# Layernorm, windowed rotary attention times SiLU-gated binary-weight FFN, with residual

A Trainium2 kernel in Tile, and a series of changes to it. Each change is traced through the code, then its result is given.

The kernel walks eight batches of 512 rows, and each batch has 32 attention steps of two heads plus one closing step. Within a step TensorE computes scores, VectorE masks them and finds the row extreme, ScalarE takes the exponential, and the previous step's probabilities are transposed and multiplied by the values. Between these parts the loop runs units from `fillers`, which hold the current batch's FFN and the next batch's `prepare`, and one unit per step from `late`, which holds `finish` and `combine`. Constants and weights stay in `const`, per-batch activations sit in `seq`, `once` and `hpool`, and the `raw` pool of byte weights is closed before `probs` and `hpool` open. Dependences between tiles and the release of slots order the engines, and `combine` multiplies attention by the gate, adds `x` and stores the result.

## The reference

~~~python
import numpy as np
import jax
import jax.numpy as jnp
def _softmax(x, axis=-1):
    return jax.nn.softmax(x, axis=axis)
def _gelu(x):
    return jax.nn.gelu(x, approximate=True)
def _silu(x):
    return jax.nn.silu(x)
def _sigmoid(x):
    return jax.nn.sigmoid(x)
def _layernorm(x, axis=-1, eps=1e-05):
    m = jnp.mean(x, axis=axis, keepdims=True)
    v = jnp.var(x, axis=axis, keepdims=True)
    return (x - m) / jnp.sqrt(v + eps)
def _scatter_add(tgt, idx, src, axis=0):
    return tgt.at[idx].add(src)
def _segment_sum(src, seg, n):
    return jax.ops.segment_sum(src, seg, n)
kernel_name = 'mk_recurrent_d1_jaxref_r4_19e06c'
def setup_inputs(seed: int=0):
    np.random.seed(seed)
    _w = jnp.asarray
    def _L0_attn_setup():
        import jax, jax.numpy as jnp
        import numpy as np
        EMBED_DIM = 256
        NUM_HEADS = 16
        CONTEXT = 250
        MAX_PERIOD = 10000.0
        HEAD_DIM = EMBED_DIM // NUM_HEADS
        def _apply_rope(q, k):
            B, H, T, D = q.shape
            ds = jnp.arange(D // 2, dtype=jnp.float32)
            freqs = jnp.exp(ds * (-np.log(MAX_PERIOD) * 2.0 / D))
            ts = jnp.arange(T, dtype=jnp.float32)
            ang = ts[:, None] * freqs[None, :]
            cos = jnp.cos(ang)
            sin = jnp.sin(ang)
            def rot(x):
                xr = x.reshape(B, H, T, D // 2, 2)
                xa, xb = (xr[..., 0], xr[..., 1])
                ya = xa * cos - xb * sin
                yb = xa * sin + xb * cos
                return jnp.stack([ya, yb], axis=-1).reshape(B, H, T, D)
            return (rot(q), rot(k))
        key = jax.random.key(seed)
        k1, k2, k3 = jax.random.split(key, 3)
        B, T = (2, 512)
        query = jax.random.normal(k1, (B, T, EMBED_DIM), jnp.float32)
        in_proj_w = jax.random.normal(k2, (3 * EMBED_DIM, EMBED_DIM), jnp.float32) * EMBED_DIM ** (-0.5)
        out_proj_w = jax.random.normal(k3, (EMBED_DIM, EMBED_DIM), jnp.float32) * EMBED_DIM ** (-0.5)
        return {'query': query, 'in_proj_w': in_proj_w, 'out_proj_w': out_proj_w}
    _L0_attn_in = _L0_attn_setup()
    def _L0_ffn_setup():
        import jax, jax.numpy as jnp
        import numpy as np
        import math
        D_IN = 256
        FEATURES = (1024, 1024, 256)
        BATCH, SEQ = (8, 512)
        def _conn_dense(kernel_bool, x):
            w = jnp.where(kernel_bool, jnp.float32(1.0), jnp.float32(-1.0))
            return x @ w
        key = jax.random.key(seed)
        kx, kk0, kk1, kk2 = jax.random.split(key, 4)
        x = jax.random.normal(kx, (BATCH, SEQ, D_IN), dtype=jnp.float32)
        k0 = jax.random.randint(kk0, (2 * D_IN, FEATURES[0]), 0, 2).astype(jnp.bool_)
        k1 = jax.random.randint(kk1, (FEATURES[0], FEATURES[1]), 0, 2).astype(jnp.bool_)
        k2 = jax.random.randint(kk2, (FEATURES[1], FEATURES[2]), 0, 2).astype(jnp.bool_)
        s0 = jnp.asarray(1.0 / math.sqrt(2 * D_IN), dtype=jnp.float32)
        s1 = jnp.asarray(1.0 / math.sqrt(FEATURES[0]), dtype=jnp.float32)
        s2 = jnp.asarray(1.0 / math.sqrt(FEATURES[1]), dtype=jnp.float32)
        return {'x': x, 'k0': k0, 'k1': k1, 'k2': k2, 's0': s0, 's1': s1, 's2': s2}
    _L0_ffn_in = _L0_ffn_setup()
    _d = {'L0_attn_query': _L0_attn_in['query'], 'L0_attn_in_proj_w': _L0_attn_in['in_proj_w'], 'L0_attn_out_proj_w': _L0_attn_in['out_proj_w'], 'L0_ffn_k0': _L0_ffn_in['k0'], 'L0_ffn_k1': _L0_ffn_in['k1'], 'L0_ffn_k2': _L0_ffn_in['k2'], 'L0_ffn_s0': _L0_ffn_in['s0'], 'L0_ffn_s1': _L0_ffn_in['s1'], 'L0_ffn_s2': _L0_ffn_in['s2']}
    _x0 = _d['L0_attn_query']
    _d['L0_attn_query'] = jax.random.normal(jax.random.fold_in(jax.random.key(seed), 1), (8, 512, 256), dtype=_x0.dtype)
    del _x0
    return _d
def reference(L0_attn_query, L0_attn_in_proj_w, L0_attn_out_proj_w, L0_ffn_k0, L0_ffn_k1, L0_ffn_k2, L0_ffn_s0, L0_ffn_s1, L0_ffn_s2):
    def _L0_attn_ref(query, in_proj_w, out_proj_w):
        import jax, jax.numpy as jnp
        import numpy as np
        EMBED_DIM = 256
        NUM_HEADS = 16
        CONTEXT = 250
        MAX_PERIOD = 10000.0
        HEAD_DIM = EMBED_DIM // NUM_HEADS
        def _apply_rope(q, k):
            B, H, T, D = q.shape
            ds = jnp.arange(D // 2, dtype=jnp.float32)
            freqs = jnp.exp(ds * (-np.log(MAX_PERIOD) * 2.0 / D))
            ts = jnp.arange(T, dtype=jnp.float32)
            ang = ts[:, None] * freqs[None, :]
            cos = jnp.cos(ang)
            sin = jnp.sin(ang)
            def rot(x):
                xr = x.reshape(B, H, T, D // 2, 2)
                xa, xb = (xr[..., 0], xr[..., 1])
                ya = xa * cos - xb * sin
                yb = xa * sin + xb * cos
                return jnp.stack([ya, yb], axis=-1).reshape(B, H, T, D)
            return (rot(q), rot(k))
        B, T, E = query.shape
        H, D = (NUM_HEADS, HEAD_DIM)
        proj = query @ in_proj_w.T
        qkv = proj.reshape(B, T, 3, H, D)
        q = jnp.transpose(qkv[:, :, 0], (0, 2, 1, 3))
        k = jnp.transpose(qkv[:, :, 1], (0, 2, 1, 3))
        v = jnp.transpose(qkv[:, :, 2], (0, 2, 1, 3))
        q, k = _apply_rope(q, k)
        pos = jnp.arange(T)
        delta = pos[:, None] - pos[None, :]
        mask = (delta >= 0) & (delta < CONTEXT)
        scores = jnp.einsum('bhtd,bhsd->bhts', q, k) * D ** (-0.5)
        scores = jnp.where(mask[None, None, :, :], scores, jnp.finfo(scores.dtype).min)
        attn = jax.nn.softmax(scores, axis=-1)
        x = jnp.einsum('bhts,bhsd->bhtd', attn, v)
        x = jnp.transpose(x, (0, 2, 1, 3)).reshape(B, T, E)
        return x @ out_proj_w.T
    def _L0_ffn_ref(x, k0, k1, k2, s0, s1, s2):
        import jax, jax.numpy as jnp
        import numpy as np
        import math
        D_IN = 256
        FEATURES = (1024, 1024, 256)
        BATCH, SEQ = (8, 512)
        def _conn_dense(kernel_bool, x):
            w = jnp.where(kernel_bool, jnp.float32(1.0), jnp.float32(-1.0))
            return x @ w
        h = jnp.concatenate([x, -x], axis=-1)
        h = s0 * _conn_dense(k0, h)
        h = jax.nn.relu(h) * 2
        h = s1 * _conn_dense(k1, h)
        h = jax.nn.relu(h) * 2
        h = s2 * _conn_dense(k2, h)
        return h
    x = L0_attn_query
    xn = _layernorm(x, axis=-1)
    s = _L0_attn_ref(xn, L0_attn_in_proj_w, L0_attn_out_proj_w)
    g = _silu(_L0_ffn_ref(xn, L0_ffn_k0, L0_ffn_k1, L0_ffn_k2, L0_ffn_s0, L0_ffn_s1, L0_ffn_s2))
    x = x + s * g
    return x
~~~

## The kernel

This version passes the check below.

~~~python
from contextlib import ExitStack
import concourse.bass as bass
import concourse.tile as tile
from concourse import mybir
from concourse.bass import ds, ts
from concourse.masks import make_identity
from concourse._compat import with_exitstack
F32 = mybir.dt.float32
U8 = mybir.dt.uint8
AF = mybir.ActivationFunctionType
ALU = mybir.AluOpType
HEADS = 16
CONTEXT = 250
MAX_PERIOD = 10000.0
EPS = 1e-5
MASKED = -1e30
@with_exitstack
def tile_attention_times_gated_ffn(
    ctx: ExitStack,
    tc: tile.TileContext,
    x: bass.AP,
    w_qkv: bass.AP,
    w_o: bass.AP,
    k0: bass.AP,
    k1: bass.AP,
    k2: bass.AP,
    s0: bass.AP,
    s1: bass.AP,
    s2: bass.AP,
    rope: bass.AP,
    out: bass.AP,
):
    nc = tc.nc
    P = 128
    B, T, E = x.shape
    H = HEADS
    D = E // H
    NT = T // P
    EC = E // P
    F0, F1 = k0.shape[1], k1.shape[1]
    NF0, NF1 = F0 // P, F1 // P
    WIN = 3 * P
    assert CONTEXT <= 2 * P and D == 16 and EC == 2 and NT == 4
    const = ctx.enter_context(tc.tile_pool(name="const", bufs=1))
    xpool = ctx.enter_context(tc.tile_pool(name="xpool", bufs=3))
    seq = ctx.enter_context(tc.tile_pool(name="seq", bufs=2))
    once = ctx.enter_context(tc.tile_pool(name="once", bufs=1))
    work = ctx.enter_context(tc.tile_pool(name="work", bufs=2))
    small = ctx.enter_context(tc.tile_pool(name="small", bufs=6))
    PSUM = bass.MemoryType.PSUM
    ps_s = ctx.enter_context(tc.tile_pool(name="ps_s", bufs=2, space=PSUM))
    ps_t = ctx.enter_context(tc.tile_pool(name="ps_t", bufs=2, space=PSUM))
    ps_o = ctx.enter_context(tc.tile_pool(name="ps_o", bufs=2, space=PSUM))
    ps_m = ctx.enter_context(tc.tile_pool(name="ps_m", bufs=2, space=PSUM))
    xs = {}
    def load_x(b):
        xs[b] = xpool.tile([P, NT, E], F32, tag="x", name=f"x_{b}")
        nc.sync.dma_start(xs[b], x[b].rearrange("(t p) e -> p t e", p=P))
    load_x(0)
    wqkv_sb = const.tile([P, EC, 3 * E], F32, name="wqkv_sb")
    nc.scalar.dma_start(wqkv_sb, w_qkv.rearrange("(c p) f -> p c f", p=P))
    rope_sb = const.tile([P, 2, NT, D], F32, name="rope_sb")
    for i in range(2):
        nc.sync.dma_start(rope_sb[:, i], rope[i].rearrange("(t p) d -> p t d", p=P))
    s_sb = const.tile([P, 3], F32, name="s_sb")
    for i, s in enumerate((s0, s1, s2)):
        nc.sync.dma_start(s_sb[:, i : i + 1], s.partition_broadcast(P))
    wo_sb = const.tile([P, EC, E], F32, name="wo_sb")
    nc.scalar.dma_start(wo_sb, w_o.rearrange("(c p) f -> p c f", p=P))
    raw = ctx.enter_context(ExitStack())
    raw_pool = raw.enter_context(tc.tile_pool(name="raw", bufs=1))
    kb0 = raw_pool.tile([P, 2 * EC, F0], U8, name="kb0")
    nc.scalar.dma_start(kb0, k0.rearrange("(c p) f -> p c f", p=P))
    kb1 = raw_pool.tile([P, NF0, F1], U8, name="kb1")
    nc.scalar.dma_start(kb1, k1.rearrange("(c p) f -> p c f", p=P))
    kb2 = raw_pool.tile([P, NF1, E], U8, name="kb2")
    nc.scalar.dma_start(kb2, k2.rearrange("(c p) f -> p c f", p=P))
    load_x(1)
    ident = const.tile([P, P], F32, name="ident")
    make_identity(nc, ident)
    mask = const.tile([P, WIN], F32, name="mask")
    nc.gpsimd.memset(mask, 0.0)
    nc.gpsimd.affine_select(
        out=mask, in_=mask, compare_op=ALU.is_ge, fill=MASKED,
        base=2 * P, pattern=[[-1, WIN]], channel_multiplier=1,
    )
    nc.gpsimd.affine_select(
        out=mask, in_=mask, compare_op=ALU.is_ge, fill=MASKED,
        base=CONTEXT - 1 - 2 * P, pattern=[[1, WIN]], channel_multiplier=-1,
    )
    minus_half = const.tile([P, NT], F32, name="minus_half")
    nc.gpsimd.memset(minus_half, -0.5)
    q_pads, v_pads = [], []
    for i in range(2):
        qp = const.tile([P, 2, E], F32, name=f"q_pad{i}")
        nc.vector.memset(qp, 0.0)
        q_pads.append(qp)
        vp = const.tile([P, NT, H, 2 * D], F32, name=f"v_pad{i}")
        nc.gpsimd.memset(vp, 1.0)
        v_pads.append(vp)
    w0_sb = const.tile([P, EC, F0], F32, name="w0_sb")
    w1_sb = const.tile([P, NF0, F1], F32, name="w1_sb")
    w2_sb = const.tile([P, NF1, E], F32, name="w2_sb")
    scales = const.tile([P, 3], F32, name="scales")
    def make_weights():
        nc.vector.tensor_tensor(w0_sb, kb0[:, :EC, :], kb0[:, EC:, :], ALU.subtract)
        for c in range(NF0):
            nc.gpsimd.tensor_scalar(w1_sb[:, c], kb1[:, c], 2.0, -1.0, ALU.mult, ALU.add)
        nc.gpsimd.tensor_scalar(w2_sb, kb2, 2.0, -1.0, ALU.mult, ALU.add)
        for i, by in enumerate((4.0, 2.0, -1.0)):
            nc.vector.tensor_scalar(
                scales[:, i : i + 1], s_sb[:, i : i + 1], by, None, ALU.mult
            )
    def prepare(b):
        st = {
            "xnT": seq.tile([P, EC, T], F32, tag="xnT", name=f"xnT_{b}"),
            "qT": seq.tile([P, 2, EC, T], F32, tag="qT", name=f"qT_{b}"),
            "kT": seq.tile([P, EC, T], F32, tag="kT", name=f"kT_{b}"),
            "v": v_pads[b % 2],
        }
        mv = small.tile([P, NT, 2], F32, tag="mv", name=f"mv_{b}")
        rstd = small.tile([P, NT], F32, tag="rstd", name=f"rstd_{b}")
        def stats():
            for t in range(NT):
                bn = small.tile([P, 6], F32, tag="bn", name=f"bn_{b}_{t}")
                nc.vector.bn_stats(bn, xs[b][:, t, :])
                nc.vector.bn_aggr(mv[:, t, :], bn)
            nc.vector.tensor_scalar(rstd, mv[:, :, 1], EPS, None, ALU.add)
            nc.gpsimd.tensor_tensor(rstd, rstd, minus_half, ALU.pow)
        def norm(t):
            xn = work.tile([P, E], F32, tag="xn", name=f"xn_{b}_{t}")
            nc.vector.tensor_scalar(
                xn, xs[b][:, t, :], mv[:, t, 0:1], rstd[:, t : t + 1],
                ALU.subtract, ALU.mult,
            )
            pt = ps_m.tile([P, EC, P], F32, tag="mm", name=f"xnT_ps_{b}_{t}")
            for c in range(EC):
                nc.tensor.transpose(pt[:, c, :], xn[:, ts(c, P)], ident)
            nc.scalar.copy(st["xnT"][:, :, ts(t, P)], pt)
        def qkv(t):
            qk = ps_m.tile([P, 2 * H, D], F32, tag="mm", name=f"qk_{b}_{t}")
            v = ps_m.tile([P, H, D], F32, tag="mm", name=f"v_{b}_{t}")
            for po, cols in ((qk, slice(0, 2 * E)), (v, slice(2 * E, 3 * E))):
                for c in range(EC):
                    nc.tensor.matmul(
                        po.rearrange("p h d -> p (h d)"),
                        st["xnT"][:, c, ts(t, P)],
                        wqkv_sb[:, c, cols],
                        start=(c == 0),
                        stop=(c == EC - 1),
                    )
            nc.scalar.copy(st["v"][:, t, :, 0:D], v)
            cos = rope_sb[:, 0, t : t + 1, :].to_broadcast([P, 2 * H, D])
            sin = rope_sb[:, 1, t : t + 1, :].to_broadcast([P, 2 * H, D])
            by_cos = work.tile([P, 2 * H, D], F32, tag="by_cos", name=f"by_cos_{b}_{t}")
            by_sin = work.tile([P, 2 * H, D], F32, tag="by_sin", name=f"by_sin_{b}_{t}")
            nc.vector.tensor_tensor(by_cos, qk, cos, ALU.mult)
            for i in range(2):
                nc.vector.tensor_tensor(
                    by_sin[:, :, i::2], qk[:, :, 1 - i :: 2], sin[:, :, i::2], ALU.mult
                )
            qp = q_pads[t % 2]
            for par in range(2):
                a, s = (
                    z[:, :H].rearrange("p (j two) d -> p j two d", two=2)[:, :, par]
                    for z in (by_cos, by_sin)
                )
                o = qp[:, par].rearrange("p (j two d) -> p j two d", two=2, d=D)
                nc.gpsimd.tensor_tensor(o[:, :, par], a, s, ALU.add)
            k = work.tile([P, H, D], F32, tag="k", name=f"k_{b}_{t}")
            nc.gpsimd.tensor_tensor(k, by_cos[:, H:], by_sin[:, H:], ALU.add)
            st["rot", t] = qp, k.rearrange("p h d -> p (h d)")
        def turn(t):
            qp, k = st.pop(("rot", t))
            pq = ps_m.tile([P, 2, EC, P], F32, tag="mm", name=f"qT_ps_{b}_{t}")
            for par in range(2):
                for c in range(EC):
                    nc.tensor.transpose(pq[:, par, c, :], qp[:, par, ts(c, P)], ident)
            for par in range(2):
                nc.scalar.copy(st["qT"][:, par, :, ts(t, P)], pq[:, par])
            pk = ps_m.tile([P, EC, P], F32, tag="mm", name=f"kT_ps_{b}_{t}")
            for c in range(EC):
                nc.tensor.transpose(pk[:, c, :], k[:, ts(c, P)], ident)
            nc.vector.tensor_copy(st["kT"][:, :, ts(t, P)], pk)
        units = [stats, lambda: norm(0)]
        for t in range(NT):
            if t + 1 < NT:
                units.append(lambda t=t: (norm(t + 1), qkv(t)))
            else:
                units.append(lambda t=t: qkv(t))
            units.append(lambda t=t: turn(t))
        return st, units
    def ffn(b, st):
        gate = once.tile([P, NT, E], F32, tag="gate", name=f"gate_{b}")
        st["gate"] = gate
        h1 = hpool.tile([P, NF0, T], F32, tag="h1", name=f"h1_{b}")
        h2 = hpool.tile([P, NF1, T], F32, tag="h2", name=f"h2_{b}")
        def layer(dst, src, w, nc_in, scale, f):
            ph = ps_m.tile([P, T], F32, tag="mm", name=f"h_ps_{b}_{f}")
            for c in range(nc_in):
                nc.tensor.matmul(
                    ph, w[:, c, ts(f, P)], src[:, c, :],
                    start=(c == 0), stop=(c == nc_in - 1),
                )
            nc.scalar.activation(dst[:, f, :], ph, AF.Relu, scale=scale)
        def last(t):
            pz = ps_m.tile([P, E], F32, tag="mm", name=f"z_ps_{b}_{t}")
            for c in range(NF1):
                nc.tensor.matmul(
                    pz, h2[:, c, ts(t, P)], w2_sb[:, c, :],
                    start=(c == 0), stop=(c == NF1 - 1),
                )
            den = work.tile([P, E], F32, tag="den", name=f"den_{b}_{t}")
            nc.scalar.activation(den, pz, AF.Exp, scale=scales[:, 2:3])
            z = work.tile([P, E], F32, tag="z", name=f"z_{b}_{t}")
            nc.vector.tensor_scalar(z, pz, s_sb[:, 2:3], None, ALU.mult)
            nc.gpsimd.tensor_scalar(den, den, 1.0, None, ALU.add)
            nc.vector.reciprocal(den, den)
            nc.gpsimd.tensor_tensor(gate[:, t, :], z, den, ALU.mult)
        units = []
        for f in range(NF0):
            units.append(
                lambda f=f: layer(h1, st["xnT"], w0_sb, EC, scales[:, 0:1], f)
            )
        for f in range(NF1):
            units.append(lambda f=f: layer(h2, h1, w1_sb, NF0, scales[:, 1:2], f))
        for t in range(NT):
            units.append(lambda t=t: last(t))
        return units
    pairs = [
        (8 * c + 2 * r + par, 8 * c + 2 * (r + 1) + par)
        for c in range(EC)
        for par in range(2)
        for r in (0, 2)
    ]
    def scores(b, st, t, h):
        j0 = max(0, t - 2)
        n = (t + 1 - j0) * P
        par, c, r = h % 2, h // 8, 32 * (h % 8 // 2)
        sc = ps_s.tile([P, WIN], F32, tag="sc", name=f"sc_{b}_{t}_{h}")
        nc.tensor.matmul(
            sc[:, :n],
            st["qT"][r : r + 32, par, c, ts(t, P)],
            st["kT"][r : r + 32, c, ds(j0 * P, n)],
            start=True,
            stop=True,
        )
        neg = probs.tile([P, WIN], F32, tag="neg", name=f"neg_{b}_{t}_{h}")
        low = small.tile([P, 1], F32, tag="low", name=f"low_{b}_{t}_{h}")
        nc.vector.tensor_tensor_reduce(
            out=neg[:, :n], in0=sc[:, :n], in1=mask[:, WIN - n :],
            scale=-(D ** -0.5), scalar=3e38, op0=ALU.add, op1=ALU.min, accum_out=low,
        )
        p = probs.tile([P, WIN], F32, tag="p", name=f"p_{b}_{t}_{h}")
        nc.scalar.activation(p[:, :n], neg[:, :n], AF.Exp, bias=low, scale=-1.0)
        return p
    def values(b, st, t, h, p, po):
        j0 = max(0, t - 2)
        nk = t + 1 - j0
        pt = ps_t.tile([P, 3, P], F32, tag="pt", name=f"pt_{b}_{t}_{h}")
        for j in range(nk):
            nc.tensor.transpose(pt[:, j, :], p[:, ts(j, P)], ident)
        pT = probs.tile([P, 3, P], F32, tag="pT", name=f"pT_{b}_{t}_{h}")
        if h % 4 < 2:
            nc.vector.tensor_copy(pT[:, :nk], pt[:, :nk])
        else:
            nc.scalar.copy(pT[:, :nk], pt[:, :nk])
        i = h % 4
        def weighted():
            for j in range(nk):
                nc.tensor.matmul(
                    po[32 * i : 32 * i + 32, h // 4, :],
                    st["v"][:, j0 + j, h, :],
                    pT[:, j, :],
                    start=(j == 0),
                    stop=(j == nk - 1),
                )
        return weighted
    def finish(b, st, t, po):
        oT = work.tile([P, 4, P], F32, tag="oT", name=f"oT_{b}_{t}")
        nc.scalar.copy(oT, po)
        def normalise():
            pn = ps_m.tile([P, H, 2 * D], F32, tag="mm", name=f"o_ps_{b}_{t}")
            for k in range(4):
                nc.tensor.transpose(
                    pn[:, 4 * k : 4 * k + 4, :].rearrange("p h d -> p (h d)"),
                    oT[:, k, :],
                    ident,
                )
            rs = small.tile([P, H, 1], F32, tag="rs", name=f"rs_{b}_{t}")
            nc.vector.reciprocal(rs, pn[:, :, D : D + 1])
            o = work.tile([P, H, D], F32, tag="o", name=f"o_{b}_{t}")
            nc.vector.tensor_tensor(
                o, pn[:, :, 0:D], rs.to_broadcast([P, H, D]), ALU.mult
            )
            st["o", t] = o.rearrange("p h d -> p (h d)")
        def turn():
            o = st.pop(("o", t))
            pn = ps_m.tile([P, EC, P], F32, tag="mm", name=f"on_ps_{b}_{t}")
            for c in range(EC):
                nc.tensor.transpose(pn[:, c, :], o[:, ts(c, P)], ident)
            onT = work.tile([P, EC, P], F32, tag="onT", name=f"onT_{b}_{t}")
            nc.vector.tensor_copy(onT, pn)
            st["onT", t] = onT
        def project():
            onT = st.pop(("onT", t))
            pp = ps_m.tile([P, E], F32, tag="mm", name=f"att_ps_{b}_{t}")
            for c in range(EC):
                nc.tensor.matmul(
                    pp, onT[:, c, :], wo_sb[:, c, :],
                    start=(c == 0), stop=(c == EC - 1),
                )
            nc.scalar.copy(st["att"][:, t, :], pp)
        return [normalise, turn, project]
    def combine(b, st, t):
        att = st["att"][:, t, :]
        nc.vector.tensor_tensor(att, att, st["gate"][:, t, :], ALU.mult)
        nc.gpsimd.tensor_tensor(att, att, xs[b][:, t, :], ALU.add)
        nc.sync.dma_start(out[b, ts(t, P), :], att)
    st, units = prepare(0)
    for u in units[:2]:
        u()
    make_weights()
    raw.close()
    probs = ctx.enter_context(tc.tile_pool(name="probs", bufs=3))
    hpool = ctx.enter_context(tc.tile_pool(name="hpool", bufs=1))
    for u in units[2:]:
        u()
    late = []
    for b in range(B):
        if b + 2 < B:
            load_x(b + 2)
        st["att"] = once.tile([P, NT, E], F32, tag="att", name=f"att_{b}")
        fillers = ffn(b, st)
        nxt = None
        if b + 1 < B:
            nxt, ahead = prepare(b + 1)
            gap = len(fillers) / len(ahead)
            for i, u in enumerate(ahead):
                fillers.insert(int(i * gap) + i, u)
        steps = [(t, pr) for t in range(NT) for pr in pairs]
        every = len(fillers) / len(steps)
        done = 0
        pending = None
        po = None
        for n, (t, pr) in enumerate(steps + [(None, None)]):
            if t is not None:
                if pr is pairs[0]:
                    po_now = ps_o.tile([P, 4, P], F32, tag="po", name=f"po_{b}_{t}")
                cur = (t, pr, [scores(b, st, t, h) for h in pr], po_now)
            else:
                cur = None
            if pending is not None:
                pt_, ppr, ps, ppo = pending
                weighted = [
                    values(b, st, pt_, h, p, ppo) for h, p in zip(ppr, ps, strict=True)
                ]
            if late:
                late.pop(0)()
            while done < len(fillers) and done < (n + 1) * every:
                fillers[done]()
                done += 1
            if pending is not None:
                for w in weighted:
                    w()
                if ppr is pairs[-1]:
                    late += finish(b, st, pt_, ppo)
            pending = cur
        late += [
            lambda b=b, st=st: [combine(b, st, t) for t in range(NT)]
        ]
        st = nxt
    for u in late:
        u()
def _rope(t, d):
    import numpy as np
    i = np.arange(d // 2, dtype=np.float32)
    freqs = np.exp(i * np.float32(-np.log(MAX_PERIOD) * 2.0 / d)).astype(np.float32)
    ang = np.arange(t, dtype=np.float32)[:, None] * freqs[None, :]
    cos, sin = np.cos(ang), np.sin(ang)
    both = np.stack([cos, cos], -1), np.stack([-sin, sin], -1)
    return np.stack([z.reshape(t, d) for z in both]).astype(np.float32)
def kernel(**inputs):
    import numpy as np
    import concourse.bacc as bacc
    from concourse.bass_utils import run_bass_kernel_spmd
    given = {k: np.asarray(v) for k, v in inputs.items()}
    x = given["L0_attn_query"]
    B, T, E = x.shape
    laid_out = {
        "x": x,
        "w_qkv": given["L0_attn_in_proj_w"].T,
        "w_o": given["L0_attn_out_proj_w"].T,
        "k0": given["L0_ffn_k0"].view(np.uint8),
        "k1": given["L0_ffn_k1"].view(np.uint8),
        "k2": given["L0_ffn_k2"].view(np.uint8),
        "s0": given["L0_ffn_s0"].reshape(1),
        "s1": given["L0_ffn_s1"].reshape(1),
        "s2": given["L0_ffn_s2"].reshape(1),
        "rope": _rope(T, E // HEADS),
    }
    nc = bacc.Bacc("TRN2", target_bir_lowering=False, num_devices=1)
    arrays, args = {}, []
    for name, a in laid_out.items():
        a = np.ascontiguousarray(a)
        arrays[f"in_{name}_dram"] = a
        args.append(
            nc.dram_tensor(
                f"in_{name}_dram", a.shape, mybir.dt.from_np(a.dtype), kind="ExternalInput"
            ).ap()
        )
    args.append(nc.dram_tensor("out_dram", (B, T, E), F32, kind="ExternalOutput").ap())
    with tile.TileContext(nc) as tc:
        tile_attention_times_gated_ffn(tc, *args)
    r = run_bass_kernel_spmd(nc, [arrays], core_ids=[0])
    return r.results[0]["out_dram"]
~~~

## The check

Each version is built for the chip and then run in the instruction-level simulator with its race detector on. The run must end, and the outputs must be finite and agree with the reference within bounds. A version can fail by a data race (a PSUM bank conflict among them), a semaphore race, a deadlock, NaN or inf, wrong values, a read of memory that it has not written, or a refusal by the build. The simulator fills memory that was never written with NaN and refuses most reads of bytes that still belong to an earlier tile. Tile gives a tile its slot at its first write; tiles of one tag take their slots in the order in which the code first writes them, while other ready work may be reordered; a deadlock over slots is found when the kernel is built.

## Change 1, to the kernel above

~~~diff
--- before.py
+++ after.py
@@ -191,7 +191,7 @@
             units.append(lambda t=t: turn(t))
         return st, units
     def ffn(b, st):
-        gate = once.tile([P, NT, E], F32, tag="gate", name=f"gate_{b}")
+        gate = seq.tile([P, NT, E], F32, tag="gate", name=f"gate_{b}")
         st["gate"] = gate
         h1 = hpool.tile([P, NF0, T], F32, tag="h1", name=f"h1_{b}")
         h2 = hpool.tile([P, NF1, T], F32, tag="h2", name=f"h2_{b}")
@@ -204,6 +204,9 @@
                 )
             nc.scalar.activation(dst[:, f, :], ph, AF.Relu, scale=scale)
         def last(t):
+            if t == 0:
+                st["gate"] = once.tile([P, NT, E], F32, tag="gate", name=f"gate_{b}")
+            gate = st["gate"]
             pz = ps_m.tile([P, E], F32, tag="mm", name=f"z_ps_{b}_{t}")
             for c in range(NF1):
                 nc.tensor.matmul(
@@ -304,6 +307,8 @@
             st["onT", t] = onT
         def project():
             onT = st.pop(("onT", t))
+            if t == 0:
+                st["att"] = once.tile([P, NT, E], F32, tag="att", name=f"att_{b}")
             pp = ps_m.tile([P, E], F32, tag="mm", name=f"att_ps_{b}_{t}")
             for c in range(EC):
                 nc.tensor.matmul(
@@ -330,7 +335,6 @@
     for b in range(B):
         if b + 2 < B:
             load_x(b + 2)
-        st["att"] = once.tile([P, NT, E], F32, tag="att", name=f"att_{b}")
         fillers = ffn(b, st)
         nxt = None
         if b + 1 < B:
@@ -391,9 +395,9 @@
         "x": x,
         "w_qkv": given["L0_attn_in_proj_w"].T,
         "w_o": given["L0_attn_out_proj_w"].T,
-        "k0": given["L0_ffn_k0"].view(np.uint8),
-        "k1": given["L0_ffn_k1"].view(np.uint8),
-        "k2": given["L0_ffn_k2"].view(np.uint8),
+        "k0": given["L0_ffn_k0"],
+        "k1": given["L0_ffn_k1"],
+        "k2": given["L0_ffn_k2"],
         "s0": given["L0_ffn_s0"].reshape(1),
         "s1": given["L0_ffn_s1"].reshape(1),
         "s2": given["L0_ffn_s2"].reshape(1),
~~~

The change requests `gate` from `seq`, requests it again from `once` in `last(0)`, moves the request for `att` into `project` at `t == 0`, and passes `k0`, `k1`, `k2` as booleans. Two things are to be checked: whether all pools fit in SBUF with the unwritten `gate` tiles of `seq`, and whether the DMAs into `kb0`, `kb1`, `kb2` keep one-byte values without a cast.

`seq` has `bufs=2`, and a tag asked of a pool reserves one slot per buffer; the first write only decides which tile takes which slot. The added tag `gate` therefore costs `seq` 2 × 4 KiB, although `last(0)` replaces `st["gate"]` before anything is written to it. `seq` comes to 2 × (4 + 8 + 4 + 4) = 40 KiB, while `once` still holds `gate` and `att`, 8 KiB. With `const` at 78.6, `xpool` at 12, `work` at 24 and `small` at 1.1, that is 163.7 KiB. `raw.close()` gives back 14 KiB, and `probs` raises the sum to 177.2. `hpool` needs 32 for `h1` and `h2`, 209.2 in all. The Trainium skill (SBUF — State Buffer) leaves 224 − 16 = 208 KiB usable.

A numpy boolean is one byte holding 0 or 1, the same byte that the `uint8` view named. `kb0`, `kb1` and `kb2` stay `U8` tiles of 4, 8 and 2 KiB, so this place adds nothing to the sum. `hpool` cannot be placed.

Verdict: the build refuses it.

Result: the version was refused by the build.

~~~text
ValueError: Not enough space for pool "hpool" with 32 kb per partition, max_allocated=0 in MemoryType.SB. There was 30.625 kb per partition left
  Pool allocated at kernel.py:331
  line 418, in kernel: tile_attention_times_gated_ffn(tc, *args)
~~~

## Change 2, to the kernel above

~~~diff
--- before.py
+++ after.py
@@ -191,8 +191,6 @@
             units.append(lambda t=t: turn(t))
         return st, units
     def ffn(b, st):
-        gate = once.tile([P, NT, E], F32, tag="gate", name=f"gate_{b}")
-        st["gate"] = gate
         h1 = hpool.tile([P, NF0, T], F32, tag="h1", name=f"h1_{b}")
         h2 = hpool.tile([P, NF1, T], F32, tag="h2", name=f"h2_{b}")
         def layer(dst, src, w, nc_in, scale, f):
@@ -204,6 +202,9 @@
                 )
             nc.scalar.activation(dst[:, f, :], ph, AF.Relu, scale=scale)
         def last(t):
+            if t == 0:
+                st["gate"] = once.tile([P, NT, E], F32, tag="gate", name=f"gate_{b}")
+            gate = st["gate"]
             pz = ps_m.tile([P, E], F32, tag="mm", name=f"z_ps_{b}_{t}")
             for c in range(NF1):
                 nc.tensor.matmul(
@@ -304,6 +305,8 @@
             st["onT", t] = onT
         def project():
             onT = st.pop(("onT", t))
+            if t == 0:
+                st["att"] = once.tile([P, NT, E], F32, tag="att", name=f"att_{b}")
             pp = ps_m.tile([P, E], F32, tag="mm", name=f"att_ps_{b}_{t}")
             for c in range(EC):
                 nc.tensor.matmul(
@@ -330,7 +333,7 @@
     for b in range(B):
         if b + 2 < B:
             load_x(b + 2)
-        st["att"] = once.tile([P, NT, E], F32, tag="att", name=f"att_{b}")
+        st["att"] = seq.tile([P, NT, E], F32, tag="att", name=f"att_{b}")
         fillers = ffn(b, st)
         nxt = None
         if b + 1 < B:
@@ -391,9 +394,9 @@
         "x": x,
         "w_qkv": given["L0_attn_in_proj_w"].T,
         "w_o": given["L0_attn_out_proj_w"].T,
-        "k0": given["L0_ffn_k0"].view(np.uint8),
-        "k1": given["L0_ffn_k1"].view(np.uint8),
-        "k2": given["L0_ffn_k2"].view(np.uint8),
+        "k0": given["L0_ffn_k0"],
+        "k1": given["L0_ffn_k1"],
+        "k2": given["L0_ffn_k2"],
         "s0": given["L0_ffn_s0"].reshape(1),
         "s1": given["L0_ffn_s1"].reshape(1),
         "s2": given["L0_ffn_s2"].reshape(1),
~~~

The change requests `gate` in `last(0)`, requests `att` from `seq` and again from `once` in `project` at `t == 0`, and passes `k0`, `k1`, `k2` as booleans. Two things are to be checked: whether all pools fit in SBUF with the unwritten `att` tiles of `seq`, and whether the DMAs into `kb0`, `kb1`, `kb2` keep one-byte values without a cast.

`st["att"] = seq.tile([P, NT, E], F32, tag="att", name=f"att_{b}")` asks `seq` for a fourth tag. Each of its tiles is 4 × 256 × 4 bytes = 4 KiB, and `bufs=2` reserves two. `project` at `t == 0` puts a tile of `once` into `st["att"]` before any copy into it, so the two slots in `seq` are never written, yet the pool is sized by its tags and counts them.

The pools that stay open are `const` 78.6 KiB, `xpool` 12, `seq` 2 × 20 = 40, `once` 8 for `gate` and `att`, `work` 24 and `small` 1.1, together 163.7. After `raw.close()`, `probs` takes 3 × 4.5 = 13.5, which makes 177.2. `hpool` holds `h1` and `h2` of 16 KiB each, and 209.2 exceeds the 208 KiB usable on trn2.

The booleans are single bytes of 0 or 1, and the `U8` tiles they fill lie in `raw`, already closed by then. They do not enter the sum, and `hpool` finds too little room.

Verdict: the build refuses it.

Result: the version was refused by the build.

~~~text
ValueError: Not enough space for pool "hpool" with 32 kb per partition, max_allocated=0 in MemoryType.SB. There was 30.625 kb per partition left
  Pool allocated at kernel.py:329
  line 417, in kernel: tile_attention_times_gated_ffn(tc, *args)
~~~

## Change 3, to the kernel above

~~~diff
--- before.py
+++ after.py
@@ -191,8 +191,6 @@
             units.append(lambda t=t: turn(t))
         return st, units
     def ffn(b, st):
-        gate = once.tile([P, NT, E], F32, tag="gate", name=f"gate_{b}")
-        st["gate"] = gate
         h1 = hpool.tile([P, NF0, T], F32, tag="h1", name=f"h1_{b}")
         h2 = hpool.tile([P, NF1, T], F32, tag="h2", name=f"h2_{b}")
         def layer(dst, src, w, nc_in, scale, f):
@@ -204,6 +202,9 @@
                 )
             nc.scalar.activation(dst[:, f, :], ph, AF.Relu, scale=scale)
         def last(t):
+            if t == 0:
+                st["gate"] = once.tile([P, NT, E], F32, tag="gate", name=f"gate_{b}")
+            gate = st["gate"]
             pz = ps_m.tile([P, E], F32, tag="mm", name=f"z_ps_{b}_{t}")
             for c in range(NF1):
                 nc.tensor.matmul(
~~~

The change moves the request for `gate` from the start of `ffn` into `last` at `t == 0`, still from `once`, and has each `last(t)` read it from `st`. Two things are to be checked: whether `combine` of one batch reads `gate` before `last(0)` of the next first writes its tile, and whether every `last(t)` and `combine` of a batch finds that batch's `gate` in `st`.

`combine` of batch b enters `late` behind the three units that `finish` returned for t = 3. `late.pop(0)()` runs once per step, ahead of that step's fillers, so in batch b + 1 those units fall at n = 0 to 2 and `combine` at n = 3. The fillers are 20 `ffn` units with 10 `prepare` units, one before every two. `last(0)` is at position 25, reached when 25 < (n + 1) × 30/32, at n = 26. Batch 7 has only the 20, and 16 < (n + 1) × 20/32 gives n = 25. The four reads of `gate` thus precede the gpsimd write that takes the one slot; that write waits for them, and they need nothing behind it.

`st` inside `last` is the parameter of `ffn`, and the `late` lambda binds `st=st`, so `st = nxt` alters neither. `last(0)` stores the tile before `last(1)` to `last(3)` fetch it, and every filler has run by n = 31. `combine` comes after that and finds its own batch's tile.

Verdict: it passes the check.

Result: the version passed the check.

## Change 4, to the kernel above

This one passes the check and is taken as given; a later change starts from it.

~~~diff
--- before.py
+++ after.py
@@ -391,9 +391,9 @@
         "x": x,
         "w_qkv": given["L0_attn_in_proj_w"].T,
         "w_o": given["L0_attn_out_proj_w"].T,
-        "k0": given["L0_ffn_k0"].view(np.uint8),
-        "k1": given["L0_ffn_k1"].view(np.uint8),
-        "k2": given["L0_ffn_k2"].view(np.uint8),
+        "k0": given["L0_ffn_k0"],
+        "k1": given["L0_ffn_k1"],
+        "k2": given["L0_ffn_k2"],
         "s0": given["L0_ffn_s0"].reshape(1),
         "s1": given["L0_ffn_s1"].reshape(1),
         "s2": given["L0_ffn_s2"].reshape(1),
~~~

## Change 5, on top of change 4

~~~diff
--- before.py
+++ after.py
@@ -191,8 +191,6 @@
             units.append(lambda t=t: turn(t))
         return st, units
     def ffn(b, st):
-        gate = once.tile([P, NT, E], F32, tag="gate", name=f"gate_{b}")
-        st["gate"] = gate
         h1 = hpool.tile([P, NF0, T], F32, tag="h1", name=f"h1_{b}")
         h2 = hpool.tile([P, NF1, T], F32, tag="h2", name=f"h2_{b}")
         def layer(dst, src, w, nc_in, scale, f):
@@ -204,6 +202,9 @@
                 )
             nc.scalar.activation(dst[:, f, :], ph, AF.Relu, scale=scale)
         def last(t):
+            if t == 0:
+                st["gate"] = once.tile([P, NT, E], F32, tag="gate", name=f"gate_{b}")
+            gate = st["gate"]
             pz = ps_m.tile([P, E], F32, tag="mm", name=f"z_ps_{b}_{t}")
             for c in range(NF1):
                 nc.tensor.matmul(
@@ -304,6 +305,8 @@
             st["onT", t] = onT
         def project():
             onT = st.pop(("onT", t))
+            if t == 0:
+                st["att"] = once.tile([P, NT, E], F32, tag="att", name=f"att_{b}")
             pp = ps_m.tile([P, E], F32, tag="mm", name=f"att_ps_{b}_{t}")
             for c in range(EC):
                 nc.tensor.matmul(
@@ -330,7 +333,6 @@
     for b in range(B):
         if b + 2 < B:
             load_x(b + 2)
-        st["att"] = once.tile([P, NT, E], F32, tag="att", name=f"att_{b}")
         fillers = ffn(b, st)
         nxt = None
         if b + 1 < B:
~~~

The change moves the requests for `gate` and `att`, both still from `once`, into `last` and `project` respectively, each at `t == 0`. Two things are to be checked: whether `combine` of one batch reads `att` and `gate` before the next batch first writes their single slots, and whether `project(0)` and `last(0)` set both entries of `st` before any other use of them.

`finish` for t = 3 is added at n = 32, and `combine` follows it in `late`; one unit is popped per step, so in the next batch `combine` runs at n = 3. There the first `finish` is added at n = 8, and `project(0)`, its third unit, runs at n = 11. `last(0)` is filler 25 of 30 and runs at n = 26, or filler 16 of 20 in batch 7, at n = 25. The old `att` and `gate` are thus used up in code before either slot is first written again. The new ScalarE copy into `att` waits for the four output DMAs, the gpsimd write of `gate` for four VectorE reads, and none of these depends on the new tiles.

`project` and `combine` alone use `st["att"]`, and `project(0)` at n = 11 precedes `project(1)` at n = 19. `last(0)` runs before the other three `last` units. `finish` and `ffn` hold `st` as a parameter and the lambda binds `st=st`, so each batch keeps its own dictionary, and both entries exist before use.

Verdict: it passes the check.

Result: the version passed the check.

## Change 6, to the kernel above

~~~diff
--- before.py
+++ after.py
@@ -330,7 +330,7 @@
     for b in range(B):
         if b + 2 < B:
             load_x(b + 2)
-        st["att"] = once.tile([P, NT, E], F32, tag="att", name=f"att_{b}")
+        st["att"] = seq.tile([P, NT, E], F32, tag="att", name=f"att_{b}")
         fillers = ffn(b, st)
         nxt = None
         if b + 1 < B:
~~~

The change requests `att` from `seq`, which has two buffers, instead of `once`, which has one; `gate` stays in `once`. Two things are to be checked: whether `seq` with two `att` slots still fits in SBUF beside the other pools once `probs` and `hpool` are open, and whether `combine` and its output DMA finish with `att` before `project` writes that slot two batches later.

`seq` gains a tag of 4 KiB in two slots and becomes 2 × (4 + 8 + 4 + 4) = 40 KiB, while `once` keeps only `gate`, 4 KiB. The rest is `const` 78.6, `xpool` 12, `work` 24 and `small` 1.1, which makes 159.7. `raw.close()` returns its 14 KiB before `probs` takes 13.5 and `hpool` 32, so the largest sum is 205.2 KiB. The Trainium skill (SBUF — State Buffer) leaves 208 KiB usable on trn2, so every pool is placed.

`att` of batch b is last touched in `combine`, popped from `late` at step 3 of batch b + 1: a VectorE multiply, a gpsimd add and `nc.sync.dma_start(out[b, ts(t, P), :], att)` for each of four t. The tile of batch b + 1 takes the other slot. Batch b + 2 first writes `att` in `project(0)` at step 11, since its `finish` is added at step 8. That ScalarE copy waits until all users of the old tile, the four DMAs included, are done, and none of them needs the new tile. The slot passes on without a race or a circle.

Verdict: it passes the check.

Result: the version passed the check.
